# A change to a kernel

A Trainium2 kernel in Tile. Each change is traced through the code before it is run; then its result is given, and at the end why.

## The inputs

From the reference program:

~~~python
kernel_name = 'mk_xattn_ffn_d1_seqx_r8_18c863'
~~~

The reference program's inputs, by name, type and shape:

~~~text
x: float32 [8, 128, 512]
ctx_4096: float32 [8, 128, 512]
mask_1x1xSxS2_bk0: bool [1, 1, 128, 128]
L0_xattn_Wq: float32 [512, 4096]
L0_xattn_Wk: float32 [512, 1024]
L0_xattn_Wv: float32 [512, 1024]
L0_xattn_Wo: float32 [4096, 512]
L0_ffn_w1: float32 [1376, 512]
L0_ffn_w2: float32 [1376, 512]
L0_ffn_w3: float32 [512, 1376]
~~~

## The kernel

This version passes the check below.

~~~python
import math
from contextlib import ExitStack
import numpy as np
import concourse.bass as bass
import concourse.tile as tile
from concourse import mybir
from concourse.masks import make_identity
from concourse._compat import with_exitstack
F32 = mybir.dt.float32
F32R = mybir.dt.float32r
BF16 = mybir.dt.bfloat16
I32 = mybir.dt.int32
U8 = mybir.dt.uint8
AF = mybir.ActivationFunctionType
ALU = mybir.AluOpType
AX = mybir.AxisListType
P = 128
B, T, D = 8, 128, 512
NH, NKV, HD = 32, 8, 128
G = NH // NKV
H = 1376
KT = D // P
NHT = (H + P - 1) // P
EPS = 1e-5
ATTN_MULT = 0.08838834764831845
CAP = 30.0
BLK = 64
NG = 44
NF4 = np.array(
    [-1.0, -0.6961928009986877, -0.5250730514526367, -0.39491748809814453,
     -0.28444138169288635, -0.18477343022823334, -0.09105003625154495, 0.0,
     0.07958029955625534, 0.16093020141124725, 0.24611230194568634,
     0.33791524171829224, 0.44070982933044434, 0.5626170039176941,
     0.7229568362236023, 1.0], dtype=np.float32)
BOUNDS = (NF4[:-1] + NF4[1:]) * np.float32(0.5)
BIG = 2.0 ** 100
NEG = [i for i in range(15) if NF4[i] < 0]
POS = [i for i in range(15) if NF4[i + 1] > 0]
def tables():
    e = np.arange(0, HD, 2, dtype=np.float32)
    inv = (np.float32(1.0) / np.float32(10000.0) ** (e / np.float32(HD))).astype(np.float32)
    phase = np.arange(T, dtype=np.float32)[:, None] * inv[None, :]
    phase = np.tile(phase, (1, 2)).T
    cos, sin = np.cos(phase).astype(np.float32), np.sin(phase).astype(np.float32)
    sgn = sin.copy()
    sgn[:HD // 2] *= -1
    bias = np.array([np.nextafter(BOUNDS[i], np.float32(np.inf)) if i in NEG else -BOUNDS[i]
                     for i in range(15)] + [0], dtype=np.float32) * np.float32(BIG)
    return (np.ascontiguousarray(np.stack([cos, sgn], axis=1)),
            np.ascontiguousarray(np.broadcast_to(bias, (P, 16))))
@with_exitstack
def block_kernel(ctx: ExitStack, tc: tile.TileContext, x, ctxt, mask, wq, wk, wv, wo, w1, w2, w3, w12t, w3_t,
                 rope_tab, nf_bias, out):
    nc = tc.nc
    V, S, Q, E = nc.vector, nc.scalar, nc.gpsimd, nc.tensor
    cp = ctx.enter_context(tc.tile_pool(name="const", bufs=1))
    dram = ctx.enter_context(tc.tile_pool(name="dram", bufs=1, space=bass.MemoryType.DRAM))
    ps = ctx.enter_context(tc.tile_pool(name="ps", bufs=2, space=bass.MemoryType.PSUM))
    tp = ctx.enter_context(tc.tile_pool(name="tp", bufs=2))
    nf = ctx.enter_context(tc.tile_pool(name="nf", bufs=2))
    xp = ctx.enter_context(tc.tile_pool(name="xp", bufs=2))
    ctx.enter_context(tc.manual_schedule())
    def bank(tag, name):
        shape = [P, 1024 if tag == "pv" else 512]
        return ps.tile(shape, F32, tag=tag, name=name, bufs=2 if tag == "q" else 1)[:, :512]
    w12t_d = dram.tile([NHT, 2, P, 2, KT, P], F32, name="w12t_d")
    kr_d = dram.tile([NKV, 2, P, 512], F32, name="kr_d")
    v_d = dram.tile([NKV, P, B, HD], F32, name="v_d")
    scale_d = dram.tile([2, 2, 8, NHT * P], F32, name="scale_d")
    scale3_d = dram.tile([2, NG + 2, 4, P], F32, name="scale3_d")
    ident = cp.tile([P, P], F32, name="ident")
    make_identity(nc, ident)
    warm = bank("pv", "warm")
    for k in range(15):
        E.transpose(warm[:, k % 4 * P:(k % 4 + 1) * P], ident, ident)
    tab = cp.tile([P, 2, T], F32, name="tab")
    bias = cp.tile([P, 16], F32, name="bias")
    acc = [cp.tile([P, D], F32, name=f"acc{b}") for b in range(B)]
    def rsqrt(v, y, n, name, E=V):
        i = tp.tile([P, n], I32, tag="rs_i", name=f"i_{name}")
        t = tp.tile([P, n], F32, tag="rs_t", name=f"t_{name}")
        V.tensor_single_scalar(i, v.bitcast(I32), 1, op=ALU.logical_shift_right)
        V.tensor_scalar(y.bitcast(I32), i, -1.0, float(0x5F3759DF), ALU.mult, ALU.add)
        for _ in range(3):
            E.tensor_tensor(t, y, y, ALU.mult)
            if E is V:
                E.scalar_tensor_tensor(t, t, -0.5, v, ALU.mult, ALU.mult)
                E.scalar_tensor_tensor(y, t, 1.5, y, ALU.add, ALU.mult)
            else:
                E.tensor_tensor(t, t, v, ALU.mult)
                E.tensor_scalar(t, t, -0.5, 1.5, ALU.mult, ALU.add)
                E.tensor_tensor(y, y, t, ALU.mult)
    def rsqrt_apart(v, y, n, name):
        p = ps.tile([P, 1024], F32, tag="c", name=f"rp_{name}", bufs=1)
        i, r = p[:, :n].bitcast(I32), p[:, 512:512 + n]
        t = tp.tile([P, n], F32, tag="rs_t", name=f"t_{name}")
        V.tensor_single_scalar(i, v.bitcast(I32), 1, op=ALU.logical_shift_right)
        V.tensor_scalar(r.bitcast(I32), i, -1.0, float(0x5F3759DF), ALU.mult, ALU.add)
        for k in range(3):
            V.tensor_tensor(t, v, r, ALU.mult)
            V.scalar_tensor_tensor(t, t, -0.5, r, ALU.mult, ALU.mult)
            V.scalar_tensor_tensor(y if k == 2 else r, t, 1.5, r, ALU.add, ALU.mult)
    class LayerNorm:
        def __init__(self, bs, name):
            self.bs, self.name = list(bs), name
            self.mv = tp.tile([P, len(self.bs), 2], F32, tag="ln_mv", name=f"mv_{name}")
        def sums(self, b):
            st = tp.tile([P, 6], F32, tag="ln_st", name=f"st_{self.name}_{b}")
            V.bn_stats(st, acc[b])
            V.bn_aggr(self.mv[:, self.bs.index(b)], st)
        def finish(self, engine=V, apart=False):
            n = len(self.bs)
            self.y = tp.tile([P, n], F32, tag="ln_y", name=f"y_{self.name}")
            v = tp.tile([P, n], F32, tag="ln_v", name=f"v_{self.name}")
            if apart:
                S.activation(v, self.mv[:, :, 1], AF.Copy, bias=EPS)
                rsqrt_apart(v, self.y, n, self.name)
                return
            V.tensor_single_scalar(v, self.mv[:, :, 1], EPS, op=ALU.add)
            rsqrt(v, self.y, n, self.name, engine)
        def rows(self, b, tag="xn"):
            i = self.bs.index(b)
            xn = tp.tile([P, D], F32, tag=tag, name=f"xn_{self.name}_{b}")
            V.tensor_scalar(xn, acc[b], self.mv[:, i, 0:1], self.y[:, i:i + 1], ALU.subtract, ALU.mult)
            return xn
    def split(hi, lo, src, engine):
        S.copy(hi, src)
        engine.tensor_tensor(lo, src, hi, ALU.subtract)
    def transposed(hi, lo, src, name, tag):
        pt = bank(tag, f"pt_{name}")
        for k in range(KT):
            E.transpose(pt[:, k * P:(k + 1) * P], src[:, k * P:(k + 1) * P], ident)
        return lambda: split(hi, lo, pt.rearrange("p (k t) -> p k t", k=KT), V)
    def product(out, pairs, start=True, stop=True):
        n = len(pairs)
        for i, ((ah, al), (bh, bl)) in enumerate(pairs):
            for j, (a, b) in enumerate([(ah, bl), (ah, bh), (al, bh)]):
                E.matmul(out, a, b, start=start and i + j == 0, stop=stop and i == n - 1 and j == 2)
    def scales(a, r, w):
        V.tensor_reduce(a, blocks(w), AX.X, ALU.max, apply_absolute_value=True)
        Q.tensor_single_scalar(r, a, 2.0 ** -126, op=ALU.max)
        return lambda: V.reciprocal(r, r)
    def blocks(ap):
        return ap.rearrange("p (b k) -> p b k", k=BLK)
    class Unit:
        p = P
        def tile(self, tag, name, dtype=F32, bufs=2):
            return nf.tile([P, 1024], dtype, tag=tag, name=f"{name}_{self.name}", bufs=bufs)[:self.p, :self.n]
        def bound(self, i):
            m = self.tile("nf_m", f"nm_{i}", BF16, 3)
            up = i in POS
            S.activation(m, self.w, AF.Relu, bias=bias[:self.p, i:i + 1], scale=BIG if up else -BIG)
            step = float(NF4[i + 1] - NF4[i])
            if i == NEG[-1]:
                self.c = ps.tile([P, 1024], F32, tag="c", name=f"nc_{self.name}", bufs=1)[:self.p, :self.n]
                V.tensor_single_scalar(self.c, m, step, op=ALU.min)
            else:
                V.scalar_tensor_tensor(self.c, m, step, self.c, ALU.min,
                                       ALU.subtract if i == POS[0] else ALU.add)
        def normalize(self):
            Q.tensor_tensor(self.w, self.w, self.s, ALU.mult)
        def begin(self):
            self.s = self.scale(0)
    class Down(Unit):
        def __init__(self, h0, h1):
            self.name, self.tiles = f"w3_{h0}", range(h0 // P, (h1 + P - 1) // P)
            self.p, self.n = min(P, h1 - h0), len(self.tiles) * D
        def part(self, t, h):
            i = h - self.tiles[0]
            return t[:, i * D:(i + 1) * D]
        def scale(self, t):
            s = self.tile("nf_s", f"s{t}")
            for h in self.tiles:
                g = 1 + h * P // 32
                src = scale3_d[t, g:g + self.p // 32].rearrange("g e p -> g (e p)")
                for j in range(self.p // 32):
                    nc.sync.dma_start(self.part(s, h)[j * 32:(j + 1) * 32], src[j:j + 1].to_broadcast([32, D]))
            return s
        def load(self):
            self.w = self.tile("nf_w", "w")
            for h in self.tiles:
                nc.sync.dma_start(self.part(self.w, h), w3_t[h * P:h * P + self.p])
            self.s = self.scale(1)
        def finish(self):
            V.tensor_tensor(self.w, self.c, self.s, ALU.mult)
            for h in self.tiles:
                fresh.append(lambda tag, h=h: self.store(h))
        def store(self, h):
            leave()
            pool, tag, bufs = (f1, "w3t", 8) if h < 8 else (nf, "nf_t", 2) if h < 10 else (xp, "wide", 2)
            t = w3t[h] = pool.tile([P, 2, KT, P], F32R, tag=tag, name=f"w3t_{h}", bufs=bufs)
            own = t.rearrange("p i k c -> p i (k c)")[:self.p].rearrange("p i (c e) -> p i e c", e=4)
            split(own[:, 0], own[:, 1], self.part(self.w, h).rearrange("p (e c) -> p e c", e=4), Q)
    class Up(Unit):
        def __init__(self, js, start, r):
            self.name, self.js, self.start, self.r = f"w12_{js[0]}_{start}", js, start, r
            self.n = len(js) * KT * r
        def parts(self, t):
            n = KT * self.r
            return [(j, t[:, i * n:(i + 1) * n].rearrange("p (k h) -> p k h", k=KT)) for i, j in enumerate(self.js)]
        def scale(self, t):
            s = self.tile("nf_s", f"s{t}")
            for j, part in self.parts(s):
                for half in range(2):
                    src = scale_d[t, j, half::2, self.start:self.start + self.r]
                    nc.sync.dma_start(part[half * BLK:(half + 1) * BLK],
                                      src.unsqueeze(0).to_broadcast([BLK, KT, self.r]))
            return s
        def load(self):
            self.w = self.tile("nf_w", "w")
            n = min(H - self.start, self.r)
            for j, part in self.parts(self.w):
                if n < self.r:
                    Q.memset(part[:, :, n:], 0.0)
                nc.sync.dma_start(part[:, :, :n],
                                  w12t[j].rearrange("k p h -> p k h")[:, :, self.start:self.start + n])
            self.s = self.scale(1)
        def finish(self):
            V.tensor_tensor(self.w, self.c, self.s, ALU.mult)
            for j, part in self.parts(self.w):
                for i in range(self.r // P):
                    to_store.append(lambda tag, h=self.start // P + i, j=j, src=part[:, :, i * P:(i + 1) * P]:
                                 self.store(h, j, src))
        def store(self, h, j, src):
            leave()
            t = nf.tile([P, 2, KT, P], F32R, tag="nf_t", name=f"dqt_{h}_{j}")
            split(t[:, 0], t[:, 1], src, Q)
            leaving.append(lambda: nc.sync.dma_start(w12t_d[h, j], t.bitcast(F32)))
    class Scales:
        def __init__(self, h):
            self.h = h
        def load(self):
            leave()
            self.w = nf.tile([P, 2 * D], F32, tag="nf_t", name=f"ws_{self.h}")
            rows = slice(self.h * P, min(H, self.h * P + P))
            n = rows.stop - rows.start
            if n < P:
                Q.memset(self.w[n:], 0.0)
            for j, w in enumerate((w1, w2)):
                nc.sync.dma_start(self.w[:n, j * D:(j + 1) * D], w[rows])
        def find(self):
            self.s = nf.tile([P, 2, 16], F32, tag="nf_ar", name=f"ar_{self.h}")
            last = scales(self.s[:, 0], self.s[:, 1], self.w)
            def later():
                last()
                fresh.append(self.turn)
            return later
        def turn(self, tag):
            pt = bank(tag, f"pt_ar_{self.h}")[:2 * 16, :P]
            E.transpose(pt, self.s.rearrange("p t b -> p (t b)"), ident)
            def later():
                t = nf.tile([2 * 16, P], F32, tag="nf_st", name=f"art_{self.h}", bufs=1)
                S.copy(t, pt)
                nc.sync.dma_start(scale_d.rearrange("t j b h -> (t j b) h")[:, self.h * P:(self.h + 1) * P], t)
            stored.append(later)
    class Scales3:
        nb = 4 * H // BLK
        s = cp.tile([P, 2, nb], F32, name="ar3")
        def __init__(self, u):
            self.u, self.cols = u, slice(u * 1024, min(4 * H, u * 1024 + 1024))
        def load(self):
            leave()
            self.w = nf.tile([P, 2 * D], F32, tag="nf_t", name=f"ws3_{self.u}")[:, :self.cols.stop - self.cols.start]
            nc.sync.dma_start(self.w, w3.rearrange("(p e) h -> p (e h)", e=4)[:, self.cols])
        def find(self):
            own = slice(self.cols.start // BLK, self.cols.stop // BLK)
            last = scales(self.s[:, 0, own], self.s[:, 1, own], self.w)
            def later():
                last()
                if self.cols.stop == 4 * H:
                    fresh.append(self.turn)
            return later
        def turn(self, tag):
            pt = bank(tag, "pt_ar3").rearrange("b (t p) -> b t p", p=P)[:self.nb, :2]
            for t in range(2):
                E.transpose(pt[:, t], self.s[:, t], ident)
            def later():
                leave()
                art = nf.tile([self.nb, 2, P], F32, tag="nf_t", name="art3")
                S.copy(art, pt)
                half = self.nb // 4 + 1
                for e in range(4):
                    first = (0, 21, 43, 64)[e]
                    g = 1 - e % 2
                    for t in range(2):
                        nc.sync.dma_start(
                            scale3_d[t, g:g + 2 * half, e].rearrange("(b g) p -> b g p", g=2),
                            art[first:first + half, t].unsqueeze(1).to_broadcast([half, 2, P]))
            stored.append(later)
    fresh, to_store, stored, leaving = [], [], [], []
    ups = [Up((j,), h * P, 2 * P) for h in range(0, NHT - 1, 2) for j in range(2)] + [Up((0, 1), (NHT - 1) * P, P)]
    units = ups + [Down(h, min(H, h + 2 * P)) for h in range(0, H, 2 * P)]
    both = [Scales(h) for h in range(NHT)]
    found = {0: [(6, both[2]), (12, both[3])]}
    found.update({i: [(12, both[3 + i])] for i in range(1, 8)})
    for i in range(6):
        found.setdefault(3 + i, []).append((14, Scales3(i)))
    def quantize():
        invert = None
        for i, u in enumerate(units):
            for k, b in enumerate(NEG[::-1] + POS):
                u.bound(b)
                if invert:
                    invert()
                    invert = None
                for when, s in found.get(i, ()):
                    if k == when - 3:
                        s.load()
                    if k == when:
                        yield 1
                        invert = s.find()
                if k == 2:
                    u.begin()
                if i + 1 < len(units):
                    if k == (9 if i in (len(ups) - 1, len(ups)) else 6 if isinstance(units[i + 1], Down) else 10):
                        units[i + 1].load()
                    if k == 13:
                        units[i + 1].normalize()
                yield u.n / 1024
                if k == 14:
                    u.finish()
                    yield u.n / 1024
    credit = [0]
    stream = quantize()
    def pump(n):
        credit[0] += n
        while credit[0] > 0:
            credit[0] -= next(stream, n + credit[0])
    def store(tag="s"):
        if to_store:
            to_store.pop(0)(tag)
        to_store.extend(fresh)
        fresh.clear()
    def end_store():
        if stored:
            stored.pop()()
    def leave():
        while leaving:
            leaving.pop(0)()
    def wide(name, pool=xp):
        return pool.tile([P, 2, KT, 512], F32R, tag="wide", name=name)
    wp = ctx.enter_context(tc.tile_pool(name="wp", bufs=2))
    a1 = ctx.enter_context(tc.tile_pool(name="a1", bufs=1))
    with ExitStack() as c1:
        xT = [wide(f"xT_{i}") for i in range(2)]
        cq = a1.tile([P, 2, T], F32, name="cq")
        mt = a1.tile([P, T], F32, name="mt")
        qr = []
        raw_pool = []
        early, again = list(acc), acc[:4]
        def stage(src, shape, name):
            if early or again:
                raw = (early or again).pop(0)
            else:
                raw = raw_pool[-1].tile([P, 512], F32, tag="raw", name=f"raw_{name}", bufs=3 if len(raw_pool) > 1 else 4)
            if len(shape) == 3:
                raw = raw[:, :shape[1] * shape[2]].rearrange("p (k n) -> p k n", k=shape[1])
            nc.sync.dma_start(raw, src)
            return raw
        def columns(w, h, name):
            raw = stage(w[h], [P, KT, HD], name)
            t = wp.tile([P, 2, KT, HD], F32R, tag="wq", name=name, bufs=6)
            return t, lambda: split(t[:, 0], t[:, 1], raw, V if name in ("wk_3", "wq_1_0") else Q)
        def halves(name):
            return tp.tile([P, 2, 4, T], F32, tag="cs", name=f"cs_{name}")
        def rope(dst, src, table, name, engine):
            hd = HD // 2
            every = lambda ap: ap.unsqueeze(1).to_broadcast([P, 4, T])
            src4 = src.rearrange("p (b t) -> p b t", t=T)
            cs = halves(name)
            c, s = cs[:, 0], cs[:, 1]
            S.copy(s[:hd], src4[hd:])
            S.copy(s[hd:], src4[:hd])
            V.tensor_tensor(c, src4, every(table[:, 0]), ALU.mult)
            Q.tensor_tensor(s, s, every(table[:, 1]), ALU.mult)
            return lambda: engine.tensor_tensor(dst, c, s, ALU.add)
        def rope_swapped(src, table, name):
            hd = HD // 2
            cs = halves(name)
            V.tensor_tensor(cs, src.rearrange("p (b t) -> p b t", t=T).unsqueeze(1).to_broadcast([P, 2, 4, T]),
                            table.unsqueeze(2).to_broadcast([P, 2, 4, T]), ALU.mult)
            full = tp.tile([P, 4, T], F32, tag="xn", name=f"full_{name}")
            nc.sync.dma_start(full[:hd], cs[hd:, 1])
            nc.sync.dma_start(full[hd:], cs[:hd, 1])
            def add():
                Q.tensor_tensor(full, cs[:, 0], full, ALU.subtract)
                return full
            return add
        wqt, todo = {}, {}
        def load_q(kv, g):
            wqt[kv, g], todo["q", kv, g] = columns(wq, kv * G + g, f"wq_{kv}_{g}")
        def of_head(u, g):
            if not qr:
                qr.extend(a1.tile([P, 4, 4, T], F32R, tag="qr", name=f"qr_{j}", bufs=2) for j in range(2))
            return [t[:, g] if u % 2 else t[:, :, g] for t in qr]
        def of_batch(u, bb):
            return [t[:, :, bb] if u % 2 else t[:, bb] for t in qr]
        def q_proj(u, g):
            kv, half = divmod(u, 2)
            pq = bank("q", f"pq_{u}_{g}")
            w, t = wqt[kv, g], xT[half]
            product(pq, [((w[:, 0, k], w[:, 1, k]), (t[:, 0, k], t[:, 1, k])) for k in range(KT)])
            return lambda: rope_swapped(pq, cq, f"q{u}_{g}")
        with ExitStack() as c3:
            kv1 = c3.enter_context(tc.tile_pool(name="kv1", bufs=2))
            raw_pool.append(kv1)
            kv1.tile([P, 32], F32, name="apart_1", bufs=1)
            cT = [kv1.tile([P, KT, B * T], F32R, name=f"cT_{i}", bufs=1) for i in range(2)]
            wkt, wvt = {}, {}
            def load_c(half, k):
                cols = slice(half * 512, half * 512 + 512)
                raw = stage(ctxt[k * P:(k + 1) * P, cols], [P, 512], f"c_{half}_{k}")
                return lambda: split(cT[0][:, k, cols], cT[1][:, k, cols], raw, V)
            def load_v(j, k):
                raw = stage(wv[k * P:(k + 1) * P, j * 512:(j + 1) * 512], [P, 512], f"wv_{j}_{k}")
                if (j, k // 2) not in wvt:
                    wvt[j, k // 2] = kv1.tile([P, 2, 2, 512], F32R, tag="wv", name=f"wv_{j}_{k}", bufs=3)
                t = wvt[j, k // 2]
                return lambda: split(t[:, 0, k % 2], t[:, 1, k % 2], raw, (V, Q)[j])
            def load_k3(k, _):
                raw = stage(wk[:3, :, k].rearrange("v p c -> p v c"), [P, 3, HD], f"wk3_{k}")
                for kv in range(3):
                    if k == 0:
                        wkt[kv] = wp.tile([P, 2, KT, HD], F32R, tag="wq", name=f"wk_{kv}", bufs=6)
                def later():
                    for kv in range(3):
                        S.copy(wkt[kv][:, 0, k], raw[:, kv])
                    for kv in range(3):
                        V.tensor_tensor(wkt[kv][:, 1, k], raw[:, kv], wkt[kv][:, 0, k], ALU.subtract)
                return later
            def load_k(kv, _):
                wkt[kv], later = columns(wk, kv, f"wk_{kv}")
                return later
            def load_first_q(g, _):
                load_q(0, g)
                return todo["q", 0, g]
            three = []
            def k_three(half):
                cols = slice(half * 512, half * 512 + 512)
                if half == 0:
                    pks = [bank(tag, f"pk_{kv}_0") for kv, tag in enumerate(("q", "q", "wo"))]
                else:
                    pc = ps.tile([P, 1024], F32, tag="c", name="pk_01_1", bufs=1)
                    pks = [pc[:, :512], pc[:, 512:], bank("s", "pk_2_1")]
                for k in range(KT):
                    steps = [(kv, i) for i in range(3) for kv in range(3)]
                    if half or k == KT - 1:
                        steps.sort()
                    for kv, i in steps:
                        a, b = ((0, 0), (0, 1), (1, 0))[i]
                        E.matmul(pks[kv], wkt[kv][:, a, k], cT[b][:, k, cols], start=k + i == 0,
                                 stop=(k, i) == (KT - 1, 2))
                three.extend(pks)
            def k_proj(kv, half):
                if kv < 3:
                    if kv == 0:
                        k_three(half)
                    pk = three.pop(0)
                else:
                    cols = slice(half * 512, half * 512 + 512)
                    pk = bank("wo" if (kv, half) == (6, 1) else "q", f"pk_{kv}_{half}")
                    w = wkt[kv]
                    product(pk, [((w[:, 0, k], w[:, 1, k]), (cT[0][:, k, cols], cT[1][:, k, cols])) for k in range(KT)])
                def later():
                    kr = kv1.tile([P, 512], F32, tag="kr", name=f"kr_{kv}_{half}")
                    add = rope(kr.rearrange("p (b t) -> p b t", t=T), pk, tab, f"k{kv}_{half}",
                               V if kv < 3 else Q)
                    def last():
                        add()
                        nc.sync.dma_start(kr_d[kv, half], kr)
                    return last
                return later
            def v_proj(j, b):
                own = slice(b * T, b * T + T)
                pv = bank(("pv", "wo")[b % 2], f"pvp_{j}_{b}")
                product(pv, [((cT[0][:, k, own], cT[1][:, k, own]),
                              (wvt[j, k // 2][:, 0, k % 2], wvt[j, k // 2][:, 1, k % 2])) for k in range(KT)])
                def later():
                    pool, tag, bufs = (wp, "wq", 6) if (j, b) in ((1, 6), (1, 7)) else (kv1, "vs", 2)
                    v = pool.tile([P, 4, HD], F32, tag=tag, name=f"v_{j}_{b}", bufs=bufs)
                    S.copy(v, pv.rearrange("p (a d) -> p a d", a=4))
                    return lambda: nc.sync.dma_start(
                        v_d[4 * j:4 * j + 4, :, b, :].rearrange("a p d -> p a d"), v)
                return later
            mk8 = a1.tile([P, T], U8, name="mk8")
            def masks():
                mf = tp.tile([P, P], F32, tag="xn", name="mf")
                V.tensor_copy(mf, mk8)
                ones = tp.tile([P, P], F32, tag="xn", name="ones")
                Q.memset(ones, 1.0)
                some = tp.tile([P, T], F32, tag="t_some", name="some", bufs=1)
                def turn():
                    pm = bank("s", "pm")
                    E.transpose(pm[:, :T], mf, ident)
                    V.tensor_copy(mt, pm[:, :T])
                def count():
                    pa = bank("s", "pa")
                    E.matmul(pa[:, :T], ones, mt, start=True, stop=True)
                    V.tensor_single_scalar(some, pa[:, :T], 1.0, op=ALU.min)
                    V.tensor_tensor(cq, tab, some.unsqueeze(1).to_broadcast([P, 2, T]), ALU.mult)
                    V.tensor_scalar(some, some, -1.0, 1.0, ALU.mult, ALU.add)
                    V.tensor_tensor(mt, mt, some, ALU.max)
                steps.extend([turn, count])
            def normal(b):
                own = slice(b % 4 * T, b % 4 * T + T)
                return transposed(xT[b // 4][:, 0, :, own], xT[b // 4][:, 1, :, own], xn.pop(b), f"x{b}", "s")
            tiles = [("k", 0, 0), ("k", 1, 0), ("k", 2, 0), ("k", 0, 1), ("k", 1, 1), ("k", 2, 1),
                     ("v", 0, 0), ("v", 0, 1), ("k", 3, 0), ("v", 0, 2), ("k", 3, 1), ("v", 0, 3),
                     ("k", 4, 0), ("v", 0, 4), ("k", 4, 1), ("v", 0, 5), ("k", 5, 0), ("v", 0, 6),
                     ("k", 5, 1), ("v", 0, 7), ("k", 6, 0), ("k", 6, 1), ("k", 7, 0), ("v", 1, 0),
                     ("v", 1, 1), ("k", 7, 1)] + [("v", 1, b) for b in range(2, 6)] + [("q", 0, g) for g in range(G)]
            tiles += [("v", 1, 6), ("v", 1, 7)]
            def first_q(u, g):
                evac = q_proj(u, g)
                def later():
                    add = evac()
                    def last():
                        full = add()
                        tails.append(lambda: split(*of_head(u, g), full, V))
                    return last
                return later
            make = {"k": k_proj, "v": v_proj, "q": first_q}
            plan = [[] for _ in range(len(tiles) + 1)]
            def load_tab(*_):
                nc.sync.dma_start(tab, rope_tab)
                return lambda: None
            load = {"t": load_tab, "w": load_k3, "k": load_k, "c": load_c, "v": load_v, "q": load_first_q}
            loads = [(-1, what, *own) for k in range(KT) for what, own in (("c", (0, k)), ("w", (k, 0)))]
            loads += [(-1, "t", 0, 0)] + [(n, "c", 1, k) for k, n in enumerate((0, 0, 1, 2))]
            loads += [(2 + k // 2, "v", 0, k) for k in range(KT)] + [(5, "k", 3, 0), (9, "k", 4, 0)]
            loads += [(12, "k", 5, 0), (15, "k", 6, 0), (17, "v", 1, 0), (18, "v", 1, 1), (19, "k", 7, 0)]
            loads += [(20, "v", 1, 2), (21, "v", 1, 3)] + [(24 + 2 * g, "q", g, 0) for g in range(G)]
            ready = []
            def advance(n):
                while True:
                    while loads and (early or len(ready) < 4) and loads[0][0] < n + 7:
                        when, what, i, j = loads.pop(0)
                        ready.append((when, load[what](i, j)))
                    if not ready or ready[0][0] > n:
                        return
                    ready.pop(0)[1]()
            plan[2] += [lambda: nc.sync.dma_start(bias, nf_bias), both[0].load]
            plan[1] += [lambda: nc.sync.dma_start(mk8, mask)]
            plan[4] += [both[1].load]
            inverts = []
            plan[6] += [lambda: inverts.append(both[0].find())]
            plan[7] += [lambda: inverts.pop()()]
            plan[8] += [lambda: inverts.append(both[1].find())]
            plan[9] += [lambda: inverts.pop()()]
            plan[12] += [units[0].load]
            plan[14] += [units[0].normalize]
            for b in range(B):
                plan[2 + b].append(lambda b=b: nc.sync.dma_start(acc[b], x[b]))
            ln = LayerNorm(range(B), "x")
            xn, turned = {}, {}
            advance(-1)
            for b in range(B):
                plan[10 + (b + 1) // 2].append(lambda b=b: ln.sums(b))
                n = 18 + 2 * b if b < 6 else 23 + b
                plan[n].append(lambda b=b: xn.update({b: ln.rows(b)}))
                plan[n + 1].append(lambda b=b: turned.update({b: normal(b)}))
                plan[n + 2].append(lambda b=b: turned[b]())
            steps = []
            plan[6].append(masks)
            plan[9].append(lambda: steps.pop(0)())
            plan[13].append(lambda: steps.pop(0)())
            plan[15].append(lambda: ln.finish(apart=True))
            evac, last, tails = None, None, []
            for n, (what, i, j) in enumerate(tiles):
                if n == 4:
                    last()
                    last = None
                for f in tails:
                    f()
                tails.clear()
                done = evac() if evac else None
                evac = make[what](i, j)
                if last:
                    last()
                last = done
                advance(n)
                end_store()
                for f in plan[n]:
                    f()
                if 9 <= n < 19 or n >= 33:
                    store()
                if n >= 15 and n != 17:
                    pump(2 if n in (24, 28) else 1)
            for f in tails:
                f()
            last()
            ending = evac()
            for f in plan[len(tiles)]:
                f()
        at = c1.enter_context(tc.tile_pool(name="at", bufs=2))
        raw_pool.append(at)
        wot, krt, vt, em, aT, ad = {}, {}, {}, {}, {}, {}
        def load_o(kv, g):
            h = kv * G + g
            raw = stage(wo[h * HD:(h + 1) * HD], [P, D], f"wo_{kv}_{g}")
            t = wot[kv, g] = at.tile([P, 2, D], F32R, tag="wo", name=f"wo_{kv}_{g}", bufs=8)
            todo["o", kv, g] = lambda: split(t[:, 0], t[:, 1], raw, Q if kv or g > 1 else V)
        def load_key(kv, half):
            raw = stage(kr_d[kv, half], [P, 512], f"kr_{kv}_{half}")
            t = krt[kv, half] = at.tile([P, 2, 512], F32R, tag="kr", name=f"krt_{kv}_{half}", bufs=2)
            todo["k", kv, half] = lambda: split(t[:, 0], t[:, 1], raw, Q if kv else V)
        def load_kv(kv):
            vt[kv] = at.tile([P, B, HD + 1], F32, tag="v", name=f"vt_{kv}")
            nc.sync.dma_start(vt[kv][:, :, :HD], v_d[kv])
            Q.memset(vt[kv][:, :, HD:], 1.0)
        def where(i):
            u, bb = divmod(i, 4)
            return u, u // 2, (u % 2) * 4 + bb, bb
        def scores(i):
            u, kv, b, bb = where(i)
            pl = bank("s", f"pl_{i}")
            k = krt[kv, u % 2][:, :, bb * T:(bb + 1) * T]
            product(pl.rearrange("p (g t) -> p g t", t=T), [((k[:, 0], k[:, 1]), of_batch(u, bb))])
            th = at.tile([P, 512], F32, tag="th", name=f"th_{i}", bufs=3)
            S.activation(th, pl, AF.Tanh, scale=ATTN_MULT / CAP)
            S.activation(th, th, AF.Exp, scale=CAP)
            em[i] = th.rearrange("p (g t) -> p g t", g=G)
            Q.tensor_tensor(em[i], em[i], mt.unsqueeze(1).to_broadcast([P, G, T]), ALU.mult)
        def values(i):
            u, kv, b, bb = where(i)
            ad[i] = at.tile([P, G, HD], F32, tag="ad", name=f"ad_{i}")
            pv = ps.tile([P, G, 256], F32, tag="pv", name=f"pv_{i}", bufs=1)
            for g in range(G):
                E.matmul(pv[:, g, :HD + 1], em[i][:, g], vt[kv][:, b], start=True, stop=True)
            rs = tp.tile([P, G], F32, tag="rs", name=f"rs_{i}")
            V.reciprocal(rs.unsqueeze(2), pv[:, :, HD:HD + 1])
            V.tensor_tensor(ad[i], pv[:, :, :HD], rs.unsqueeze(2).to_broadcast([P, G, HD]), ALU.mult)
        def turn(i):
            aT[i] = at.tile([P, 2, G, T], F32R, tag="aT", name=f"aT_{i}")
            transposed(aT[i][:, 0], aT[i][:, 1], ad[i].rearrange("p g d -> p (g d)"), f"a{i}", "q")()
        def project(i):
            u, kv, b, bb = where(i)
            po = bank("wo", f"po_{i}")
            product(po, [((aT[i][:, 0, g], aT[i][:, 1, g]), (wot[kv, g][:, 0], wot[kv, g][:, 1]))
                         for g in range(G)])
            V.tensor_tensor(acc[b], acc[b], po, ALU.add)
        early.extend(at.tile([P, 512], F32, tag="th", name=f"raw_{name}", bufs=3) for name in ("kr_0", "wo_0"))
        load_key(0, 0)
        load_kv(0)
        ending()
        todo["k", 0, 0]()
        for g in range(G):
            load_o(0, g)
        end_store()
        N = 2 * NKV * 4
        xT2 = {}
        def normal2(b, xn, tag):
            if b % 4 == 0:
                xT2[b // 4] = wide(f"xT2_{b // 4}")
            t = xT2[b // 4]
            own = slice(b % 4 * T, b % 4 * T + T)
            return transposed(t[:, 0, :, own], t[:, 1, :, own], xn, f"y{b}", tag)
        w12, hT, ups = {}, {}, []
        def load_w12(h):
            w12[h] = [wp.tile([P, 2, KT, P], F32R, tag="wq", name=f"w12_{h}_{j}", bufs=6) for j in range(2)]
            for j in range(2):
                if h < 3:
                    nc.sync.dma_start(w12[h][j].bitcast(F32), w12t_d[h, j])
                else:
                    nc.gpsimd.dma_start(w12[h][j], w12t_d[h, j])
        def gate_up(half, h, pool=None, between=None):
            t = xT2[half]
            pg, pu = bank("q", f"pg_{half}_{h}"), bank(("pv", "wo")[len(ups) % 2], f"pu_{half}_{h}")
            ups.append(h)
            def one(w, p):
                product(p, [((w[:, 0, k], w[:, 1, k]), (t[:, 0, k], t[:, 1, k])) for k in range(KT)])
            one(w12[h][0], pg)
            if between:
                between()
            one(w12[h][1], pu)
            if h % 4 == 0:
                shape, name = [P, min(4, NHT - h), 512], f"hT_{half}_{h}"
                if h == 0:
                    hT[half, 0] = a1.tile(shape, F32, tag="qr", name=name, bufs=2)
                else:
                    hT[half, h // 4] = pool.tile(shape, F32, tag="hT", name=name, bufs=4)
            def later():
                sg = (at if half + h == 0 else tp).tile([P, 512], F32, tag="th" if half + h == 0 else "cs",
                                                        name=f"sg_{half}_{h}", bufs=3 if half + h == 0 else 2)
                S.activation(sg, pg, AF.Silu)
                V.tensor_tensor(hT[half, h // 4][:, h % 4], sg, pu, ALU.mult)
            return later
        adds, whole = [], []
        due = {1: [("o", 0, g) for g in range(G)]}
        xn = {}
        def turned(ks, tags):
            for f in [normal2(k, xn[k], tag) for k, tag in zip(ks, tags)]:
                f()
        for i in range(N):
            u, kv, b, bb = where(i)
            s8 = i % 8
            tiles = {0: (0, 1), 1: (2,), 2: (3,), 3: ()}.get(i, (bb,)) if u + 1 < 2 * NKV else ()
            turns = [q_proj(u + 1, g) for g in tiles]
            if i != 2:
                adds += [f() for f in turns]
            if kv + 1 < NKV:
                if s8 == 2:
                    load_kv(kv + 1)
                if 4 <= s8:
                    load_o(kv + 1, s8 - 4)
                elif kv:
                    load_q(kv + 1, s8)
                due.setdefault(max(i + 1, 2), []).append(("q" if s8 < 4 else "o", kv + 1, s8 % 4))
            if s8 == 0 and kv:
                load_key(kv, 1)
            if s8 == (0 if kv else 1):
                due.setdefault(i + 1, []).append(("k", kv, 1))
            if s8 == 4 and kv + 1 < NKV:
                load_key(kv + 1, 0)
                due.setdefault(i + 1, []).append(("k", kv + 1, 0))
            if i == 1:
                todo[due[1].pop(0)]()
            if whole and i > 3:
                *own, full = whole.pop(0)
                split(*of_head(*own), full, Q)
            if i > 3:
                store()
                end_store()
            pump(1.5 if 3 < i < 58 else 1 if i == 58 else 0.5 if i == 3 else 0)
            if 0 <= i - 3:
                project(i - 3)
            if i in (59, 61):
                ln = LayerNorm((i - 59, i - 58), f"y{i - 59}")
            if 0 <= i - 2:
                turn(i - 2)
            if i == 2:
                adds += [f() for f in turns]
            if 59 <= i < 63:
                ln.sums(i - 59)
            if 0 <= i - 1:
                values(i - 1)
            if i == 1:
                todo[due[1].pop(0)]()
            if adds and i > 2:
                whole.append((u + 1, bb, adds.pop(0)()))
            scores(i)
            if adds and i < 3:
                whole.append((u + 1, bb, adds.pop(0)()))
            if i == 61:
                xn.update({k: pair.rows(k, "xn") for k in (0, 1)})
            pump(1.65 if 3 < i < 58 else 2 if i == 58 else 2.65 if i == 3 else 0)
            if i == 62:
                turned((0, 1), "qq")
            if i in (60, 62):
                ln.finish(Q)
                pair = ln
            leave()
            for k in due.pop(i, ()):
                todo[k]()
            if whole and 0 < i < 4:
                *own, full = whole.pop(0)
                split(*of_head(*own), full, V)
            if i == 1:
                load_q(1, 0)
                load_key(0, 1)
                load_q(1, 1)
            if i == 2:
                load_q(1, 2)
                load_q(1, 3)
            if i >= 61:
                load_w12(i - 61)
        xn.update({k: pair.rows(k, "cs") for k in (2, 3)})
        project(N - 3)
        turned((2,), "s")
        turn(N - 2)
        values(N - 1)
        turned((3,), "q")
        ln = LayerNorm((4, 5), "y1")
        ln.sums(4)
        ln.sums(5)
        project(N - 2)
        turn(N - 1)
        ln.finish()
        xn.update({k: ln.rows(k) for k in (4, 5)})
        ln = LayerNorm((6, 7), "y2")
        ln.sums(6)
        evac = gate_up(0, 0, between=lambda: project(N - 1))
        ln.sums(7)
        turned((4, 5), ("s", "wo"))
        ln.finish()
        xn.update({k: ln.rows(k, "cs") for k in (6, 7)})
        evac()
        evac = gate_up(0, 1)
        turned((6, 7), ("s", "pv"))
    f1 = ctx.enter_context(tc.tile_pool(name="f1", bufs=2))
    f1.tile([P, 32], F32, name="apart_2", bufs=1)
    w3t, hs = {}, {}
    last_hs, last_at = [(6, 0), (6, 1), (7, 0), (7, 1)], []
    def split_h(b, i):
        n = min(4, NHT - 4 * i)
        if (b, i) in last_hs:
            w = last_hs.index((b, i))
            if not last_at:
                last_at.append(wide("hs_67"))
            t = hs[b, i] = last_at[0][:, :, :, w * P:(w + 1) * P]
        else:
            t = hs[b, i] = wp.tile([P, 2, KT, P], F32R, tag="wq", name=f"hs_{b}_{i}", bufs=6)
        split(t[:, 0, :n], t[:, 1, :n], hT[b // 4, i][:, :, b % 4 * T:b % 4 * T + T], V)
    order = [(0, 2), (1, 0), (1, 1), (1, 2)] + [(half, h) for h in range(3, NHT) for half in range(2)]
    most = [(b, i) for b in range(6) for i in range(2)]
    down = most + [(b, 2) for b in (4, 0, 1, 2, 3, 5)] + [(b, i) for b in range(6, B) for i in range(3)]
    to_split = [k for k in down if k not in last_hs]
    last = len(order) - 1
    w12_at = {1: 3, 2: 4, 5: 5, 7: 6, 9: 7, 11: 8, 13: 9, 15: 10}
    for n, (half, h) in enumerate(order):
        evac()
        evac = gate_up(half, h, f1)
        pump((3.6 if n < last - 3 else 2.6) if n > 0 else 0)
        store()
        if n in w12_at:
            load_w12(w12_at[n])
        if n >= last - 3:
            split_h(*to_split.pop(0))
    evac()
    pv = ps.tile([P, 1024], F32, tag="pv", name="pd_45", bufs=1)
    pd = [bank("q", "pd_0"), bank("q", "pd_1"), bank("s", "pd_2"), bank("wo", "pd_3"), pv[:, :512], pv[:, 512:]]
    pairs = {}
    for b, i in down:
        if to_split:
            split_h(*to_split.pop(0))
        if i == 2 and b < 4:
            split_h(*last_hs[b])
        mine = pairs.setdefault(b, [])
        for h in range(4 * i, min(NHT, 4 * i + 4)):
            m = min(P, H - h * P)
            t, s = w3t[h].rearrange("p i k c -> p i (k c)"), hs[b, i]
            mine.append(((s[:m, 0, h % 4], s[:m, 1, h % 4]), (t[:m, 0], t[:m, 1])))
        if (b, i) in most:
            if i == 1:
                product(pd[b], mine, stop=False)
                mine.clear()
            pump(2)
            store()
        elif i == 2:
            o = f1.tile([P, D], F32, tag="o", name=f"o_{b}", bufs=4)
            parts = 2 if b == B - 1 else 1
            for j in range(parts):
                own = slice(j * D // parts, (j + 1) * D // parts)
                to = pd[b] if b < 6 else bank(("q", "q", "s")[b - 6 + j], f"pd_{b}_{j}")
                product(to[:, own], [(s, (th[:, own], tl[:, own])) for s, (th, tl) in mine], start=b >= 6)
                V.tensor_tensor(o[:, own], acc[b][:, own], to[:, own], ALU.add)
                nc.sync.dma_start(out[b][:, own], o[:, own])
_INS = ["x", "ctx_4096", "mask_1x1xSxS2_bk0", "L0_xattn_Wq", "L0_xattn_Wk", "L0_xattn_Wv",
        "L0_xattn_Wo", "L0_ffn_w1", "L0_ffn_w2", "L0_ffn_w3"]
def laid_out(name, a):
    if a.dtype == np.bool_:
        return a.reshape(a.shape[-2:])
    if name == "ctx_4096":
        return np.ascontiguousarray(a.reshape(B * T, D).T)
    if name in ("L0_xattn_Wq", "L0_xattn_Wk"):
        return np.ascontiguousarray(a.reshape(KT, P, -1, HD).transpose(2, 1, 0, 3))
    return a
def kernel(**inputs):
    import concourse.bacc as bacc
    from concourse.bass_utils import run_bass_kernel_spmd
    nc = bacc.Bacc("TRN2", target_bir_lowering=False, num_devices=1)
    arrays, args = {}, []
    for name in _INS:
        arrays[f"in_{name}"] = laid_out(name, np.ascontiguousarray(inputs[name]))
    arrays["in_w12t"] = np.stack([np.asarray(inputs[f"L0_ffn_w{j}"]).T.reshape(KT, P, H) for j in (1, 2)])
    arrays["in_w3t"] = np.asarray(inputs["L0_ffn_w3"]).reshape(P, 4, H).transpose(2, 1, 0).reshape(H, D)
    arrays["in_rope"], arrays["in_bias"] = tables()
    for name, a in arrays.items():
        args.append(nc.dram_tensor(name, a.shape, mybir.dt.from_np(a.dtype), kind="ExternalInput").ap())
    args.append(nc.dram_tensor("out", (B, T, D), F32, kind="ExternalOutput").ap())
    with tile.TileContext(nc) as tc:
        block_kernel(tc, *args)
    r = run_bass_kernel_spmd(nc, [arrays], core_ids=[0])
    return r.results[0]["out"]
~~~

## The check

Each version is built for the chip and then run in the instruction-level simulator with its race detector on. The run must end, and the outputs must be finite and agree with the reference within bounds. A version can fail by a data race, a semaphore race, a deadlock, NaN or inf, wrong values, a read of memory that it has not written, or a refusal by the build. The simulator fills memory that was never written with NaN and refuses most reads of bytes that still belong to an earlier tile. Tile gives a tile its slot at its first write; tiles of one tag take their slots in the order in which the code first writes them, while other ready work may be reordered; a deadlock over slots is found when the kernel is built.

## Change 1, to the kernel above

~~~diff
--- before.py
+++ after.py
@@ -718,7 +718,7 @@
             if whole and i > 3:
                 *own, full = whole.pop(0)
                 split(*of_head(*own), full, Q)
-            if i > 3:
+            if i > 4:
                 store()
                 end_store()
             pump(1.5 if 3 < i < 58 else 1 if i == 58 else 0.5 if i == 3 else 0)
@@ -749,6 +749,9 @@
             if i in (60, 62):
                 ln.finish(Q)
                 pair = ln
+            if whole and i > 3 and bb == 3:
+                *own, full = whole.pop(0)
+                split(*of_head(*own), full, Q)
             leave()
             for k in due.pop(i, ()):
                 todo[k]()
~~~

### Trace

1. Hunks.
   - Hunk 1: `if i > 3:` becomes `if i > 4:`, so the `store()` and `end_store()` pair of iteration 4 vanishes. This touches `to_store`, `fresh`, `stored`, and through them `scale_d`, tags `nf_t` and `nf_st`, and the bank given by `store`'s default tag `s`.
   - Hunk 2: after `scores(i)`, when `bb == 3` and i > 3, one `whole` entry is split into `qr_0` and `qr_1`. This touches `full` (tag `xn`), ScalarE and GpSimd.

2. Hunk 2: does the earlier split overwrite query data still needed? At i=7, u=1.
   - The top of the iteration pops (2,2), `whole.append((u + 1, bb, adds.pop(0)()))` adds (2,3), and the new lines pop it.
   - Its target is `of_head(2,3)` = `t[:, :, 3]`, which is exactly `of_batch(1,3)`. `scores(7)` reads that slab and is issued earlier in the same trip, and Tile orders the write after the read.
   - For odd targets, i=11 gives `of_head(3,3)` = `t[:, 3]`, the slab `scores(11)` has just read.

3. Does a pop go missing or hit an empty list?
   - At i=4 the top pops (1,3), left over from i=3, as before.
   - At i=8 the top finds `whole` empty and `if whole` guards it. (3,0) is appended later and popped at i=9.
   - At i=59, (15,3) is split, before `scores(60)`. At i=63 the list is empty.
   - Operands are the same SBUF tiles on the same engines; only a read of `full` moves earlier. Hunk 2 is harmless.

4. Hunk 1: what waits in `to_store` when iteration 4 begins? This needs the generator's yields, numbered.
   - There are 36 tiles. `pump` runs at n=15..35 except 17, with 2 at n=24 and 28, which gives 22 credits. Every yield costs 1, so 22 yields are consumed and credit ends at 0.
   - Unit 0: k0..k5 are yields 1–6. k6 gives 7 and 8. k7 is yield 9, where `invert()` puts `both[2].turn` in `fresh`. k8..k11 are 10–13, and k12 gives 14 and 15. k13 is 16, putting `both[3].turn` in `fresh`. k14 is 17, and `finish` runs before 18, adding two dequantization stores.
   - Unit 1: k0..k3 are yields 19–22.

5. Stores in the first loop from n=33 on, with `to_store` = [U0a, U0b] and `fresh` = [turn2, turn3]:
   - n=33 pops U0a and extends to [U0b, turn2, turn3].
   - n=34 pops U0b.
   - n=35 pops turn2, which sets `stored` = [later2].
   - The lone `end_store()` before the attention loop issues later2, so `scale_d` columns 256..383 get written. `to_store` = [turn3] remains. Columns 384..511 are unwritten, since only `both[3]` writes `self.h * P:(self.h + 1) * P` with h=3.

6. When is turn3 served now, and when is its result first read?
   - Before the change, i=4 ran `store()` then `end_store()` ahead of its pumps, issuing the DMA. Now both first run at i=5.
   - i=0..2 pump 0.
   - i=3: +0.5 runs yield 23 (credit −0.5). +2.65 gives 2.15 and runs 24, 25, 26 (credit −0.85).
   - i=4: +1.5 gives 0.65 and runs 27 (−0.35). +1.65 gives 1.30 and runs 28 and 29 (−0.70).
   - Unit 1 is at k4=23, so k8=27, k9=28, k10=29. Its only found entry is at 12, so no extra yield falls before k10.

7. What does k10 of unit 1 do? The line `units[i + 1].load()` fires at k == 10, since unit 2 is an `Up` and i=1 is not `len(ups) - 1`.
   - Unit 2 is `Up((0,), 256, 256)`. Its `load` ends with `self.s = self.scale(1)`.
   - `scale(1)` DMAs `scale_d[t, j, half::2, self.start:self.start + self.r]`, that is columns 256..511.
   - This is issued within iteration 4, while later3 is issued only in iteration 5. Tile takes dependencies from code order, so the read has no earlier writer for columns 384..511. The later write merely waits behind it.

8. Could another line have filled those bytes? `scale_d` is a DRAM tile written only in `Scales.turn`'s `later`. `both[0]` and `both[1]` fill columns 0..255 and `both[2]` fills 256..383. Nothing closes it. `normalize` then multiplies unit 2's weights by that `self.s`.

9. Slot check on the delay: turn3's `self.s` (`nf_ar`, two slots) is followed by `both[4].find` at yield 31 or so, in iteration 5 after that trip's store. No slot cycle shows there.

10. Weighing: hunk 2 is sound. Hunk 1 puts the only writer of `scale_d` columns 384..511 after unit 2's load of them, on every schedule. The forecast is a read of never-written DRAM, with NaN as its consequence if the read itself is not reported.

Verdict before the run: it reads memory that it has not written, or goes out of bounds (chance of passing: 3 in 100).

### Result

The version produced NaN or inf.

~~~text
NonfiniteError: scale_d_77 has 32768 nan elements, 50%
~~~

## Trying a fix

Step 7 found this fault: `scale(1)` of `Up((0,), 256, 256)` reads `scale_d` columns 256..511. Its broadcast spans 64·4·256 = 65536 elements; unwritten columns 384..511 give 32768, the message's 50%. Serving `both[3].turn` before the loop keeps `if i > 4:`.

~~~diff
--- before.py
+++ after.py
@@ -648,4 +648,6 @@
             load_o(0, g)
         end_store()
+        store()
+        end_store()
         N = 2 * NKV * 4
         xT2 = {}
~~~

The lone `end_store()` writes columns 256..383; the added pair then serves the remaining turn and writes 384..511, ahead of unit 2's load. Both lists are empty afterwards, as they were after the old iteration 4, so later service keeps its order. New waits are on bank `s` and the single `nf_st` slot; both are released by work issued earlier, so a deadlock looks unlikely. The early query split is the remaining risk. Chance of passing: 93 in 100.

The patched version passed the check.

The run confirms the cause: with columns 384..511 written before the attention loop, the NaN is gone. The patch cures the fault by restoring the write before its reader, and the query split passed with it, though no run tested that hunk alone; the patched version was not run on a chip. Iteration 4 stays without the pair, but `both[3].turn` now comes earlier than in the passing kernel instead of later. Iteration 4 before its first `pump` would also do.

## Why change 1 failed

The rule comes from the code: a DRAM tile's read takes its data from a writer issued earlier in the code's order, so a write issued after the read cannot feed it. Before the change, `if i > 3:` protected these columns, because the pair ran at the top of iteration 4, ahead of the pumps that reach the load. A chip would also be harmed, by whatever DRAM held in place of the scales (not run).

The trace in hindsight. The forecast was right. Step 7 decided it, resting on the counts of steps 4 to 6; recounted, the 22 yields, the leftover `turn3` and the credits −0.85 and −0.70 all hold. One clause of step 3 is too narrow: besides the read of `full`, the split's writes into `qr_0` and `qr_1` move earlier, and step 2 covers those. The result settles what step 10 left open: the missing write shows as NaN. The message does not say which half was unwritten, but the patched version, which adds only the earlier service, passes. Step 8's spread through `bound` was not observed. The pass of the patched version, with the second hunk kept, agrees with steps 2 and 3.

To carry over. When a change delays a call that drains a queue of deferred writes, follow the code's order (here, by counting the generator's yields) to see whether any load issued before the delayed call reads what that queue had yet to write.
